# A change to a kernel

A Trainium2 kernel in Tile for eight cores. Each change is traced through the code before it is run; then its result is given, and at the end why.

## The inputs

From the reference program:

~~~python
kernel_name = 'mk_adaln_d1_jaxref_r8_7e01bd'
~~~

The reference program's inputs, by name, type and shape, before any split over the cores:

~~~text
L0_attn_x: bfloat16 [16, 256, 256]
L0_attn_w_qkv: bfloat16 [768, 256]
L0_attn_b_qkv: bfloat16 [768]
L0_attn_w_o: bfloat16 [256, 256]
L0_attn_b_o: bfloat16 [256]
L0_ffn_router_w: bfloat16 [8, 256]
L0_ffn_gate_w: bfloat16 [8, 512, 256]
L0_ffn_up_w: bfloat16 [8, 512, 256]
L0_ffn_down_w: bfloat16 [8, 256, 512]
L0_c: bfloat16 [16, 256]
L0_wmod: bfloat16 [256, 1536]
~~~

## The kernel

This version passes the check below.

~~~python
from concourse import mybir
from concourse.kernels.custom_comms.operand import get_peer_info
from concourse.libnrt import PhysicalAddress
from concourse.replica_groups import logical_to_physical_core_id
from concourse.masks import make_identity, make_upper_triangular
BF = mybir.dt.bfloat16
F32 = mybir.dt.float32
I32 = mybir.dt.int32
EN = mybir.EngineType
ACT = mybir.ActivationFunctionType
ALU = mybir.AluOpType
X = mybir.AxisListType.X
P = 128
E = 8
def input_shard_spec():
    rows = ("core_a", "core_b", "hbm")
    return {"L0_attn_x": (rows, None, None), "L0_c": (rows, None)}
def kernel(tc, ins, outs):
    nc = tc.nc
    V, S, G, T, SY = nc.vector, nc.scalar, nc.gpsimd, nc.tensor, nc.sync
    x, c = ins["L0_attn_x"], ins["L0_c"]
    wqkv, bqkv = ins["L0_attn_w_qkv"], ins["L0_attn_b_qkv"]
    wo, bo = ins["L0_attn_w_o"], ins["L0_attn_b_o"]
    rw, gw, uw, dw = (ins["L0_ffn_router_w"], ins["L0_ffn_gate_w"], ins["L0_ffn_up_w"], ins["L0_ffn_down_w"])
    wmod = ins["L0_wmod"]
    out = outs[0]
    with (
        tc.sbuf_pool(name="const", bufs=1) as cp,
        tc.sbuf_pool(name="work", bufs=2) as wp,
        tc.psum_pool(name="ps", bufs=2) as pp,
        tc.manual_schedule(engines={EN.PE, EN.Activation, EN.DVE, EN.Pool}),
    ):
        def ps(tag, dt=F32):
            return pp.tile([P, 512 if dt == F32 else 1024], dt, name=f"ps{tag}" + ("" if dt == F32 else "h"), tag=tag, bufs={"A": 4, "B": 2, "C": 2}[tag])
        x_sb = cp.tile([P, 4, 256], BF, name="x_sb")
        xv = x[:, :, :].rearrange("b (n p) d -> p (b n) d", p=P)
        SY.dma_start(out=x_sb[:, 0:2, :], in_=xv[:, 0:2, :])
        cT = cp.tile([P, 2, 2], BF, name="cT")
        S.dma_start(out=cT[:].rearrange("p b k -> p (b k)"), in_=c[:, :].rearrange("b (k p) -> p (b k)", p=P), allow_slow_non_contiguous=True)
        wm = [cp.tile([P, 2, 512], BF, name=f"wm{i}") for i in range(3)]
        wmv = wmod[:, :].rearrange("(k p) m -> p k m", p=P)
        S.dma_start(out=wm[0][:], in_=wmv[:, :, 0:512])
        SY.dma_start(out=x_sb[:, 2:4, :], in_=xv[:, 2:4, :])
        S.preload_act_table(ACT.Silu)
        wT = cp.tile([P, 2, 768], BF, name="wT")
        SY.dma_start_transpose(out=wT[:], in_=wqkv[:, :])
        rows = cp.tile([8, P], BF, name="rows")
        G.dma_start(out=rows[0:6, :], in_=bqkv[:].rearrange("(n p) -> n p", p=P))
        G.dma_start(out=rows[6:8, :], in_=bo[:].rearrange("(n p) -> n p", p=P))
        rw_n = cp.tile([8, 256], BF, name="rw_n")
        SY.dma_start(out=rw_n[:], in_=rw[:, :])
        wo_n = cp.tile([P, 2, 256], BF, name="wo_n")
        SY.dma_start(out=wo_n[:], in_=wo[:, :].rearrange("(k p) d -> p k d", p=P))
        for i in range(1, 3):
            S.dma_start(out=wm[i][:], in_=wmv[:, :, 512 * i : 512 * i + 512])
        gT, uT, dT = [], [], []
        for e in range(E):
            for lst, nm, src, shp in ((gT, "g", gw, [P, 2, 512]), (uT, "u", uw, [P, 2, 512]), (dT, "d", dw, [P, 4, 256])):
                t = cp.tile(shp, BF, name=f"{nm}T{e}")
                SY.dma_start_transpose(out=t[:], in_=src[e])
                lst.append(t)
        dz = cp.tile([P, 512], BF, name="dz")
        V.memset(dz[:], 0.0)
        def warm(dst, n):
            for _ in range(n):
                T.matmul(dst, lhsT=dz[:, 0:P], rhs=dz[:, 0 : dst.free_size()], start=True, stop=True, skip_group_check=True)
        pz = ps("B")
        warm(pz[:], 7)
        mhalf = cp.tile([P, 4], F32, name="mhalf")
        V.memset(mhalf[:], -0.5)
        ident = cp.tile([P, P], BF, name="ident")
        make_identity(nc, ident[:])
        upper = cp.tile([P, P], BF, name="upper")
        make_upper_triangular(nc, upper[:])
        slot = cp.tile([P, 1], F32, name="slot")
        sl32 = cp.tile([P, 1], I32, name="sl32")
        G.iota(sl32[:], [[1, 1]], base=1, channel_multiplier=1)
        io32 = cp.tile([P, P], I32, name="io32")
        G.iota(io32[:], [[1, P]], base=1, channel_multiplier=0)
        vp = [cp.tile([P, 2, 16, 17], BF, name=f"vp{b}") for b in range(2)]
        for b in range(2):
            V.memset(vp[b][:, :, :, 16:17], 1.0)
        onesq = cp.tile([P, P], BF, name="onesq")
        iota1 = cp.tile([P, P], BF, name="iota1")
        tri = cp.tile([P, 8, 8], F32, name="tri")
        half = cp.tile([P, 2], F32, name="half")
        iv = ident[:].rearrange("p (j n r) -> p n j r", n=2, r=16)
        V.memset(tri[:], 0.0)
        mone = cp.tile([P, 1], F32, name="mone")
        V.memset(mone[:], -1.0)
        V.memset(onesq[:], 1.0)
        eps = cp.tile([P, 1], F32, name="eps")
        V.memset(eps[:], 1e-5)
        hm = cp.tile([P, 2, 4], F32, name="hm")
        def half_masks():
            for n in range(2):
                V.tensor_reduce(hm[:, n, :], iv[:, n], X, ALU.add)
            V.tensor_reduce(half[:], hm[:], X, ALU.add)
        for e in range(1, 8):
            V.memset(tri[:, e, 0:e], 1e-30)
        scf = cp.tile([P, 2, 2], F32, name="scf")
        sch = cp.tile([P, 2, 2], BF, name="sch")
        scl = cp.tile([P, 2, 2], BF, name="scl")
        S.activation(scf[:], cT[:], ACT.Silu)
        S.preload_act_table_set("natural_log_exp_and_others")
        parts = [(k, s) for k in range(2) for s in (sch, scl)]
        def mod_part(i):
            pm = ps("A")
            for m in range(4):
                for n, (k, sc) in enumerate(parts):
                    T.matmul(pm[:, 2 * m : 2 * m + 2], lhsT=wm[i][:, k, 128 * m : 128 * m + 128], rhs=sc[:, :, k], start=n == 0, stop=n == 3)
            return pm
        def mod_copy(i, pm):
            md = cp.tile([P, 2, 2, 2], F32, name=f"mod{i}")
            V.tensor_copy(md[:], pm[:, 0:8].rearrange("p (w k b) -> p w k b", w=2, k=2))
            return md[:, 0], md[:, 1]
        c1 = cp.tile([P, 2, 2], F32, name="c1")
        gab = cp.tile([P, 2, 2, 2], F32, name="gab")
        gaa = cp.tile([P, 2, 2, 2], F32, name="gaa")
        gas = cp.tile([P, 2, 2, 2], F32, name="gas")
        ga = gab[:, 0]
        bcol = cp.tile([P, 4, 2, 2], F32, name="bcol")
        brow = cp.tile([16, P], F32, name="brow")
        bdram = nc.dram_tensor("brow_dram", [16 * P], F32)
        ident32 = cp.tile([P, P], F32, name="ident32")
        bc = cp.tile([P, 4, 2, 256], F32, name="bc")
        def mod_rest(mod1, mod2):
            (ga_r, sb), (cb, gb_r) = mod1, mod2
            for i, src in enumerate((ga_r, gb_r)):
                V.scalar_tensor_tensor(gaa[:, i], src, -1.0, src, ALU.mult, ALU.max)
                V.tensor_scalar(gas[:, i], src, 0.0, 2.0, ALU.is_ge, ALU.mult)
            V.tensor_scalar(gaa[:], gaa[:], 0.25, None, ALU.max)
            V.scalar_tensor_tensor(gab[:], gas[:], -1.0, gaa[:], ALU.add, ALU.mult)
        def mod_cols(mod1, mod2):
            sb, cb = mod1[1], mod2[0]
            dst = [bcol[:, n].rearrange("p b k -> p k b") for n in range(4)]
            V.tensor_scalar(dst[0], cb, 1.0, None, ALU.add)
            V.tensor_copy(dst[1], sb)
            mod_rest(mod1, mod2)
            V.tensor_copy(dst[2], gab[:, 1])
            V.reciprocal(dst[3], gab[:, 1])
        def mod_rows_a():
            T.transpose(spare[0:16, 0:P], bcol[:].rearrange("p n b k -> p (n b k)"), ident32[:])
            scale_wo(0)
        def mod_rows_b():
            V.tensor_copy(brow[:], spare[0:16, 0:P])
            G.dma_start(out=bdram[:].rearrange("(r p) -> r p", p=P), in_=brow[:])
            scale_wo(1)
            G.dma_start(out=bc[:].rearrange("p n b d -> p (n b d)"), in_=bdram[:].partition_broadcast(P))
        cols = cp.tile([P, 8], BF, name="cols")
        kb = cp.tile([P, 2], F32, name="kb")
        qb = cp.tile([P, 2], F32, name="qb")
        qbm = cp.tile([P, 2, 2], F32, name="qbm")
        bog = cp.tile([P, 2, 2], BF, name="bog")
        rT = cp.tile([P, 2, 8], BF, name="rT")
        woT = [cp.tile([P, 2, 256], BF, name=f"woT{b}") for b in range(2)]
        def bias_columns():
            pt = ps("C", BF)
            T.transpose(pt[:, 0:8], rows[:], ident[0:8, 0:8])
            V.tensor_copy(cols[:], pt[:, 0:8])
            V.tensor_copy(qb[:], cols[:, 0:2])
            V.tensor_copy(kb[:], cols[:, 2:4])
            V.tensor_tensor(qbm[:], qb[:].unsqueeze(1).to_broadcast([P, 2, 2]), half[:].unsqueeze(2).to_broadcast([P, 2, 2]), ALU.mult)
        wogs = [cp.tile([P, 2, 256], BF, name=f"wog{b}") for b in range(2)]
        def scale_wo(b):
            for k in range(2):
                G.tensor_scalar(wogs[b][:, k, :], wo_n[:, k, :], ga[:, k, b : b + 1], None, ALU.mult)
        def out_weights_a(b):
            wog = wogs[b]
            pt = ps("C", BF)
            for t in range(2):
                for k in range(2):
                    T.transpose(pt[:, 256 * t + 128 * k : 256 * t + 128 * k + 128], wog[:, k, 128 * t : 128 * t + 128], ident[:])
            V.tensor_copy(woT[b][:], pt[:, 0:512].rearrange("p (t e) -> p t e", t=2))
        def out_weights_b():
            pb = ps("C")
            for b in range(2):
                for m in range(2):
                    for k in range(2):
                        T.matmul(pb[:, 2 * m + b : 2 * m + b + 1], lhsT=woT[b][:, k, 128 * m : 128 * m + 128], rhs=cols[:, 4 + k : 5 + k], start=k == 0, stop=k == 1)
            bg = wp.tile([P, 2, 2], F32, name="bg")
            V.tensor_tensor(bg[:], ga, cols[:, 6:8].unsqueeze(2).to_broadcast([P, 2, 2]), ALU.mult)
            V.tensor_tensor(bog[:], bg[:], pb[:, 0:4].rearrange("p (m b) -> p m b", m=2), ALU.add)
            pr = ps("C", BF)
            for k in range(2):
                T.transpose(pr[:, 8 * k : 8 * k + 8], rw_n[:, 128 * k : 128 * k + 128], ident[0:8, 0:8])
            V.tensor_copy(rT[:], pr[:, 0:16].rearrange("p (k e) -> p k e", k=2))
        def rstd(mv, n, nm):
            rs = wp.tile([P, n], F32, name=f"rs{nm}")
            V.tensor_scalar(rs[:], mv[:, :, 1], 1e-5, None, ALU.add)
            G.tensor_tensor(rs[:], rs[:], mhalf[:, 0:n], ALU.pow)
            return rs
        hT = cp.tile([P, 2, 2, 256], BF, name="hT")
        mv1 = cp.tile([P, 4, 2], F32, name="mv1")
        hn1 = [cp.tile([P, 2, 256], BF, name=f"hn1{b}") for b in range(2)]
        rs1 = cp.tile([P, 4], F32, name="rs1")
        def norm1_a():
            st = wp.tile([P, 4, 6], F32, name="st1")
            for n in range(4):
                V.bn_stats(st[:, n, :], x_sb[:, n, :])
                if n == 1:
                    V.tensor_copy(sch[:], scf[:])
                    V.tensor_tensor(scl[:], scf[:], sch[:], ALU.subtract)
            for n in range(4):
                V.bn_aggr(mv1[:, n, :], st[:, n, :])
            S.activation(rs1[:], mv1[:, :, 1], ACT.Ln, bias=eps[:])
            S.activation(rs1[:], rs1[:], ACT.Exp, scale=-0.5)
            half_masks()
            V.tensor_copy(ident32[:], ident[:])
        def norm1_b():
            nb = wp.tile([P, 1], F32, name="nb")
            V.scalar_tensor_tensor(nb[:], mv1[:, 3, 0:1], -1.0, rs1[:, 3:4], ALU.mult, ALU.mult)
            S.activation(hn1[1][:, 1, :], x_sb[:, 3, :], ACT.Identity, bias=nb[:], scale=rs1[:, 3:4])
            for n in range(2):
                center1(n)
        def center1(n):
            V.tensor_scalar(hn1[n // 2][:, n % 2, :], x_sb[:, n, :], mv1[:, n, 0:1], rs1[:, n : n + 1], ALU.subtract, ALU.mult)
        def modulate1(b):
            pt = ps("C", BF)
            for k in range(2):
                for i in range(2):
                    T.transpose(pt[:, 256 * k + 128 * i : 256 * k + 128 * i + 128], hn1[b][:, i, 128 * k : 128 * k + 128], ident[:])
            for k in range(2):
                src = pt[:, 256 * k : 256 * k + 256]
                if b == 0:
                    S.activation(hT[:, k, b, :], src, ACT.Identity, bias=sa[:, k, b : b + 1], scale=c1[:, k, b : b + 1])
                else:
                    V.tensor_scalar(hT[:, k, b, :], src, c1[:, k, b : b + 1], sa[:, k, b : b + 1], ALU.mult, ALU.add)
        qT = cp.tile([P, 2, 2, 2, 256], BF, name="qT")
        kT = cp.tile([P, 2, 2, 256], BF, name="kT")
        pqk = {}
        def proj_mm(t, w):
            p_ = pqk[t, w] = ps("CB"[t])
            for k in range(2):
                T.matmul(p_[:], lhsT=wT[:, k, 256 * w + 128 * t : 256 * w + 128 * t + 128], rhs=hT[:, k, :, :], start=k == 0, stop=k == 1)
        def proj_k(t):
            pkv = pqk[t, 1][:].rearrange("p (b q) -> p b q", b=2)
            if t == 0:
                S.activation(kT[:, t], pkv, ACT.Identity, bias=kb[:, t : t + 1])
            else:
                V.tensor_scalar(kT[:, t], pkv, kb[:, t : t + 1], None, ALU.add)
        def proj_q(t, q_):
            pqv = pqk[t, 0][:].rearrange("p (b q) -> p b q", b=2)
            for n in range(2):
                V.tensor_scalar(qT[:, n, t, :, q_], pqv[:, :, q_], qb[:, t : t + 1], half[:, n : n + 1], ALU.add, ALU.mult)
        pvs = []
        def proj_v(b):
            pv = pvs[b]
            for i in range(2):
                for k in range(2):
                    T.matmul(pv[:, 256 * i : 256 * i + 256], lhsT=hT[:, k, b, 128 * i : 128 * i + 128], rhs=wT[:, k, 512:768], start=k == 0, stop=k == 1)
        def proj_v_evac():
            for b in range(2):
                V.tensor_copy(vp[b][:, :, :, 0:16], pvs[b][:].rearrange("p (i h r) -> p i h r", i=2, r=16))
        class Group:
            pass
        order = [8 * t + 4 * jj + 2 * j + n for t in range(2) for jj in range(2) for n in range(2) for j in range(2)]
        def scores(G_):
            G_.p = {}
            for a in range(8):
                b, heads = a // 4, order[4 * (a % 4) : 4 * (a % 4) + 4]
                scs = [ps("A") for j in range(2)]
                for kt in range(2):
                    for m, h in enumerate(heads):
                        t, j, n = h // 8, h % 8 // 2, h % 2
                        r = slice(32 * j, 32 * j + 32)
                        o = 256 * (m // 2) + 128 * kt
                        T.matmul(scs[m % 2][:, o : o + 128], lhsT=kT[r, t, b, 128 * kt : 128 * kt + 128], rhs=qT[r, n, t, b, 128 * G_.g : 128 * G_.g + 128], start=True, stop=True)
                for j, sc in enumerate(scs):
                    p_ = wp.tile([P, 2, 2, P], BF, name="pT", tag=f"pT{2 * a + j}", bufs=1)
                    S.activation(p_[:], sc[:].rearrange("p (m k q) -> p m k q", m=2, k=2), ACT.Exp, scale=0.25)
                    for m in range(2):
                        G_.p[b, heads[2 * m + j]] = p_[:, m]
                yield
        def weigh(G_):
            G_.po = [ps("B") for b in range(2)]
            yield
            for a in range(8):
                b = a // 4
                for h in order[4 * (a % 4) : 4 * (a % 4) + 4]:
                    for kt in range(2):
                        T.matmul(G_.po[b][:, 17 * h : 17 * h + 17], lhsT=G_.p[b, h][:, kt, :], rhs=vp[b][:, kt, h, :], start=kt == 0, stop=kt == 1, skip_group_check=True)
                yield
        def chain(G_, slow=False):
            g = G_.g
            ahead = slow or g == 0
            sfx = f"{g}" + ("s" if slow else "")
            evac = V.tensor_copy if ahead else S.copy
            def inputs(tag, last):
                po = ps(tag)
                for i in range(2):
                    T.matmul(po[:, 256 * i : 256 * i + 256], lhsT=ident[:], rhs=x_sb[:, 2 * i + g, :], start=i == 0, stop=False, skip_group_check=True)
                for i in range(2):
                    for k in range(2):
                        o = 256 * i + 128 * k
                        T.matmul(po[:, o : o + 128], lhsT=bog[:, k, i : i + 1].to_broadcast([P, P]), rhs=ident[:], start=False, stop=last, skip_group_check=True)
                return po
            G_.x1 = cp.tile([P, 2, 256], F32, name=f"x1{sfx}")
            po = inputs("C", not ahead)
            if not ahead:
                S.copy(G_.x1[:], po[:].rearrange("p (i d) -> p i d", i=2))
            yield
            on = wp.tile([P, 2, 16, 16], BF, name="on")
            G_.rc = cp.tile([P, 2, 16], F32, name=f"rc{sfx}")
            oT = wp.tile([P, 2, 2, P], BF, name="oT")
            G_.h2T = h2T = wp.tile([P, 2, 2, P], BF, name="h2T")
            hc = wp.tile([P, 2, 256], F32, name="hc")
            h2 = cp.tile([P, 2, 256], BF, name=f"h2{sfx}")
            st = wp.tile([P, 2, 6], F32, name="st")
            mv = wp.tile([P, 2, 2], F32, name="mv")
            rs = [None, None]
            x1 = po[:].rearrange("p (i d) -> p i d", i=2) if ahead else G_.x1[:]
            def heads(i):
                pov = G_.po[i][:, 0:272].rearrange("p (h r) -> p h r", r=17)
                V.reciprocal(G_.rc[:, i, :], pov[:, :, 16])
                V.tensor_tensor(on[:, i], pov[:, :, 0:16], G_.rc[:, i, :].unsqueeze(2).to_broadcast([P, 16, 16]), ALU.mult)
            def flip(dst, src):
                pt = ps("C", BF)
                for k in range(2):
                    T.transpose(pt[:, 128 * k : 128 * k + 128], src(k), ident[:])
                evac(dst, pt[:, 0:256].rearrange("p (k q) -> p k q", k=2))
            def project(i):
                for k in range(2):
                    T.matmul(po[:, 256 * i : 256 * i + 256], lhsT=oT[:, i, k, :], rhs=woT[i][:, k, :], start=not ahead and i == 0 and k == 0, stop=k == 1, skip_group_check=True)
            def stats(i):
                if not ahead:
                    V.tensor_tensor(G_.x1[:, i], G_.x1[:, i], po[:, 256 * i : 256 * i + 256], ALU.add)
                V.bn_stats(st[:, i, :], x1[:, i, :])
                V.bn_aggr(mv[:, i, :], st[:, i, :])
                rs[i] = rstd(mv[:, i : i + 1, :], 1, f"f{i}")
            def modulate(i):
                V.scalar_tensor_tensor(hc[:, i, :], x1[:, i, :], mv[:, i, 0:1], c1b[:, i, :], ALU.subtract, ALU.mult)
                V.scalar_tensor_tensor(h2[:, i, :], hc[:, i, :], rs[i][:], sbb[:, i, :], ALU.mult, ALU.add)
            heads(0)
            yield
            flip(oT[:, 0], lambda k: on[:, 0, 8 * k : 8 * k + 8, :])
            yield
            if not ahead:
                po = ps("B")
            project(0)
            yield
            stats(0)
            yield
            heads(1)
            yield
            flip(oT[:, 1], lambda k: on[:, 1, 8 * k : 8 * k + 8, :])
            yield
            project(1)
            yield
            modulate(0)
            yield
            stats(1)
            G_.x1_copy = lambda: S.copy(G_.x1[:], x1)
            if slow:
                G_.x1_copy()
            yield
            flip(h2T[:, 0], lambda k: h2[:, 0, 128 * k : 128 * k + 128])
            yield
            modulate(1)
            yield
            flip(h2T[:, 1], lambda k: h2[:, 1, 128 * k : 128 * k + 128])
            yield
            pl = ps("C")
            for i in range(2):
                for k in range(2):
                    T.matmul(pl[:, 8 * i : 8 * i + 8], lhsT=h2T[:, i, k, :], rhs=rT[:, k, :], start=k == 0, stop=k == 1)
            lg = pl[:, 0:16].rearrange("p (i e) -> p i e", i=2)
            yield
            mx = wp.tile([P, 2], F32, name="mx")
            pe = wp.tile([P, 2, 8], F32, name="pe")
            z = wp.tile([P, 2], F32, name="z")
            z9 = wp.tile([P, 2], F32, name="z9")
            q = wp.tile([P, 2, 8, 8], F32, name="cmpq")
            sx = wp.tile([P, 2, 8], F32, name="sx")
            mask = cp.tile([P, 2, 8], BF, name=f"mask{sfx}")
            w = cp.tile([P, 2, 8], F32, name=f"w{sfx}")
            sl = wp.tile([P, 2, 8], F32, name="sl")
            V.tensor_reduce(mx[:], lg, X, ALU.max)
            V.tensor_tensor(sl[:], lg, mx[:].unsqueeze(2).to_broadcast([P, 2, 8]), ALU.subtract)
            G_.pe, G_.z, G_.mask, G_.w = pe, z, mask, w
            si = wp.tile([P, 2, 8], F32, name="si")
            if ahead:
                S.activation(pe[:], sl[:], ACT.Exp)
                if slow:
                    S.preload_act_table(ACT.Silu)
            else:
                S.activation(si[:], sl[:], ACT.Silu, bias=mone[:])
            V.tensor_tensor(q[:], sl[:].unsqueeze(2).to_broadcast([P, 2, 8, 8]), sl[:].unsqueeze(3).to_broadcast([P, 2, 8, 8]), ALU.subtract)
            yield
            V.tensor_tensor(q[:], q[:], tri[:].unsqueeze(1).to_broadcast([P, 2, 8, 8]), ALU.add)
            if not ahead:
                V.scalar_tensor_tensor(pe[:], sl[:], -1.0, si[:], ALU.add, ALU.subtract)
                V.reciprocal(pe[:], pe[:])
                V.tensor_tensor(pe[:], si[:], pe[:], ALU.mult)
            for i in range(2):
                V.scalar_tensor_tensor(q[:, i], q[:, i], 0.0, pe[:, i].unsqueeze(1).to_broadcast([P, 8, 8]), ALU.is_gt, ALU.mult)
            V.tensor_reduce(z[:], pe[:], X, ALU.add)
            V.tensor_reduce(sx[:], q[:], X, ALU.add)
            V.tensor_scalar(z9[:], z[:], 0.9, None, ALU.mult)
            V.tensor_tensor(mask[:], sx[:], z9[:].unsqueeze(2).to_broadcast([P, 2, 8]), ALU.is_le)
            yield
            pc = ps("C")
            T.matmul(pc[:, 0:16], lhsT=upper[:], rhs=mask[:].rearrange("p i e -> p (i e)"), start=True, stop=False, skip_group_check=True)
            T.matmul(pc[:, 8:16], lhsT=onesq[:], rhs=mask[:, 0, :], start=False, stop=True, skip_group_check=True)
            if g == 0:
                warm(ps("A")[:, 0:256], 4)
            V.reciprocal(z[:], z[:])
            G_.pw = cp.tile([P, 2, 8, 2], F32, name=f"pw{g}")
            G_.pos, pw = (G_.pw[:, n].rearrange("p e i -> p i e") for n in range(2))
            V.tensor_tensor(pw, pe[:], z[:].unsqueeze(2).to_broadcast([P, 2, 8]), ALU.mult)
            V.tensor_tensor(G_.pos, pc[:, 0:16].rearrange("p (i e) -> p i e", i=2), mask[:], ALU.mult)
            sel = wp.tile([P, 2, E, P], BF, name="sel")
            G_.hg = cp.tile([P, 2, E, P], BF, name=f"hg{g}")
            yield
            def select(e2, eng=V, n=2):
                for i in range(2):
                    for e in range(e2, e2 + n):
                        eng.tensor_scalar(sel[:, i, e, :], iota1[:], G_.pos[:, i, e : e + 1], None, ALU.is_equal)
            def gather(e2, evac, n=2):
                pg = ps("C")
                m = 128 * n
                for k in range(2):
                    for i in range(2):
                        T.matmul(pg[:, m * k : m * k + m], lhsT=h2[:, i, 128 * k : 128 * k + 128], rhs=sel[:, i, e2 : e2 + n, :], start=i == 0, stop=i == 1)
                evac(G_.hg[:, :, e2 : e2 + n, :], pg[:, 0 : 2 * m].rearrange("p (k e s) -> p k e s", k=2, e=n))
            if ahead:
                for e in range(2):
                    select(e, n=1)
            else:
                for e in (0, 2):
                    select(e)
            for e2 in (4, 6):
                select(e2, G)
            yield
            if ahead:
                gather(0, S.copy, 1)
                gather(1, S.copy, 1)
            else:
                gather(0, S.copy)
            yield
            if ahead:
                select(2)
            yield
            for e2 in (2, 4, 6):
                gather(e2, S.copy)
                yield
        def spread(G_):
            G_.selT = cp.tile([P, E, 2, P], BF, name=f"selT{G_.g}")
            pt = ps("C")
            T.transpose(pt[0:32, 0:P], G_.pw[:].rearrange("p n e i -> p (n e i)"), ident32[:])
            row = wp.tile([32, P], BF, name="pwrow")
            S.copy(row[:], pt[0:32, 0:P])
            dram = nc.dram_tensor(f"pw_dram{G_.g}", [2, 16 * P], BF)
            SY.dma_start(out=dram[:, :].rearrange("n (r p) -> (n r) p", p=P), in_=row[:])
            wide = cp.tile([P, 2, E, 2, P], BF, name=f"pww{G_.g}")
            wv = wide[:].rearrange("p n e i q -> p n (e i q)")
            for o in range(0, 16 * P, 8 * P):
                for n in range(2):
                    SY.dma_start(out=wv[:, n, o : o + 8 * P], in_=dram[n, o : o + 8 * P].partition_broadcast(P))
            yield
            for o in range(0, E, 2):
                V.scalar_tensor_tensor(G_.selT[:, o : o + 2], wide[:, 0, o : o + 2], slot[:], wide[:, 1, o : o + 2], ALU.is_equal, ALU.mult)
                yield
        def ffn(gs):
            todo = [(G_, e) for G_ in gs for e in range(E)]
            hs, ys = {}, {}
            def up(n):
                G_, e = todo[n]
                pgu = []
                for wt in (gT[e], uT[e]):
                    pg = ps("A")
                    for m in range(4):
                        for k in range(2):
                            T.matmul(pg[:, 128 * m : 128 * m + 128], lhsT=wt[:, k, 128 * m : 128 * m + 128], rhs=G_.hg[:, k, e, :], start=k == 0, stop=k == 1)
                    pgu.append(pg)
                return pgu
            def glu(n, pgu):
                sg = wp.tile([P, 512], BF, name="sg", bufs=3)
                hs[n] = wp.tile([P, 512], BF, name="hh", bufs=3)
                S.activation(sg[:], pgu[0][:], ACT.Silu)
                V.tensor_tensor(hs[n][:], sg[:], pgu[1][:], ALU.mult)
            def down(n):
                G_, e = todo[n]
                po = ps("A")
                for m in range(4):
                    T.matmul(po[:, 0:256], lhsT=hs[n][:, 128 * m : 128 * m + 128], rhs=dT[e][:, m, :], start=m == 0, stop=m == 3)
                ys[n] = wp.tile([P, 256], BF, name="y", bufs=8)
                S.copy(ys[n][:], po[:, 0:256])
            def scatter(n):
                G_, e = todo[n]
                if e == 0 and not G_.g:
                    G_.acc = ps("B")
                for i in range(2):
                    T.matmul(G_.acc[:, 256 * i : 256 * i + 256], lhsT=G_.selT[:, e, i, :], rhs=ys[n][:], start=e == 0 and i == 0 and not G_.g, stop=e == E - 1, skip_group_check=True)
                if e == E - 1:
                    G_.out = [cp.tile([P, 256], BF, name=f"mine{G_.g}{i}") for i in range(2)]
                    fo = wp.tile([P, 2, 256], F32, name="fo")
                    accv = G_.acc[:].rearrange("p (i d) -> p i d", i=2)
                    for i in range(2):
                        if G_.g:
                            V.tensor_tensor(G_.out[i][:], accv[:, i], gbb[:, i], ALU.mult)
                        else:
                            V.tensor_tensor(fo[:, i], accv[:, i], gbb[:, i], ALU.mult)
                            V.tensor_tensor(G_.out[i][:], fo[:, i], G_.x1[:, i], ALU.add)
            def scatters():
                for n in range(len(todo)):
                    scatter(n)
                    yield
            def experts():
                for n in range(len(todo) + 1):
                    if n < len(todo):
                        pgu = up(n)
                    yield
                    if n < len(todo):
                        glu(n, pgu)
                    yield
                    if n >= 1:
                        down(n - 1)
                    yield
            return experts(), scatters()
        flag = cp.tile([1, 16], F32, name="flag")
        flags = cp.tile([1, 8, 16], F32, name="flags")
        low = cp.tile([1, 1], F32, name="low")
        lowi = cp.tile([1, 1], I32, name="lowi")
        def guard(G_):
            ok = wp.tile([P, 2, 16], F32, name="ok")
            mn = wp.tile([P, 2], F32, name="mn")
            mb = wp.tile([P, 1], BF, name="mb")
            V.tensor_scalar(ok[:], G_.rc[:], 1e30, None, ALU.is_le)
            V.scalar_tensor_tensor(ok[:], G_.rc[:], 1e-30, ok[:], ALU.is_ge, ALU.mult)
            V.tensor_reduce(mn[:, 0:1], ok[:].rearrange("p i h -> p (i h)"), X, ALU.min)
            V.tensor_reduce(mn[:, 1:2], G_.pw[:, 0].rearrange("p e i -> p (e i)"), X, ALU.max)
            V.scalar_tensor_tensor(mb[:], mn[:, 1:2], 128.0, mn[:, 0:1], ALU.is_le, ALU.mult)
            yield
            pf = ps("C")
            T.matmul(pf[0:1, 0:1], lhsT=mb[:], rhs=onesq[:, 0:1], start=True, stop=True)
            V.tensor_copy(flag[:, 8 * G_.g : 8 * G_.g + 8], pf[0:1, 0:1].to_broadcast([1, 8]))
            yield
        def share():
            with tc.collective(replica_groups=[list(range(8))], shared_outs=[flags[:]], sems=1) as cc:
                (recv,) = cc.sems
                inc = cc.remote_dma_broadcast_einops(flags[:], flag[:], remote_sem=recv, repeat="R p f -> S p R f")
                cc.wait_inc(recv, inc, acquire=[flags[:]])
            yield
        def decide(gs):
            V.tensor_reduce(low[:], flags[:].rearrange("p r f -> p (r f)"), X, ALU.min)
            V.tensor_copy(lowi[:], low[:])
            v = nc.values_load(lowi[:], engines=[EN.PE, EN.Activation, EN.DVE, EN.Pool], min_val=0, max_val=128, skip_runtime_bounds_check_because="only compared with a constant")
            with tc.If(v < 128):
                for G_ in gs:
                    safe(G_)
                    send_again(G_)
        def safe(G_):
            F_ = Group()
            g = F_.g = G_.g
            F_.po = [ps("A") for b in range(2)]
            S.preload_act_table(ACT.Exp)
            for b in range(2):
                for h in range(16):
                    t, j, n = h // 8, h % 8 // 2, h % 2
                    r = slice(32 * j, 32 * j + 32)
                    sc = ps("A")
                    T.matmul(sc[:, 0:256], lhsT=qT[r, n, t, b, 128 * g : 128 * g + 128], rhs=kT[r, t, b, :], start=True, stop=True)
                    mx = wp.tile([P, 1], F32, name="smx")
                    V.tensor_reduce(mx[:], sc[:, 0:256], X, ALU.max)
                    V.tensor_scalar(mx[:], mx[:], -0.25, None, ALU.mult)
                    p_ = wp.tile([P, 256], BF, name="sp")
                    S.activation(p_[:], sc[:, 0:256], ACT.Exp, scale=0.25, bias=mx[:])
                    pt = ps("C", BF)
                    for kt in range(2):
                        T.transpose(pt[:, 128 * kt : 128 * kt + 128], p_[:, 128 * kt : 128 * kt + 128], ident[:])
                    pT = wp.tile([P, 256], BF, name="spT")
                    V.tensor_copy(pT[:], pt[:, 0:256])
                    for kt in range(2):
                        T.matmul(F_.po[b][:, 17 * h : 17 * h + 17], lhsT=pT[:, 128 * kt : 128 * kt + 128], rhs=vp[b][:, kt, h, :], start=kt == 0, stop=kt == 1, skip_group_check=True)
            ch = chain(F_, slow=True)
            for _ in range(16):
                next(ch)
            V.reciprocal(F_.z[:], F_.z[:])
            V.tensor_tensor(F_.w[:], F_.pe[:], F_.z[:].unsqueeze(2).to_broadcast([P, 2, 8]), ALU.mult)
            V.tensor_tensor(F_.w[:], F_.w[:], F_.mask[:], ALU.mult)
            acc = wp.tile([P, 2, 256], F32, name="fo")
            for e in range(E):
                hh = wp.tile([P, 4, 256], BF, name="shh", tag="hc")
                for m in range(4):
                    pg = ps("A")
                    for n, wt in enumerate((gT[e], uT[e])):
                        for k in range(2):
                            T.matmul(pg[:, 256 * n : 256 * n + 256], lhsT=wt[:, k, 128 * m : 128 * m + 128], rhs=F_.h2T[:, :, k, :], start=k == 0, stop=k == 1)
                    sg = wp.tile([P, 256], BF, name="ssg")
                    S.activation(sg[:], pg[:, 0:256], ACT.Silu)
                    V.tensor_tensor(hh[:, m, :], sg[:], pg[:, 256:512], ALU.mult)
                for i in range(2):
                    py = ps("A")
                    for m in range(4):
                        T.matmul(py[:, 0:256], lhsT=hh[:, m, 128 * i : 128 * i + 128], rhs=dT[e][:, m, :], start=m == 0, stop=m == 3)
                    if e == 0:
                        V.tensor_scalar(acc[:, i], py[:, 0:256], F_.w[:, i, e : e + 1], None, ALU.mult)
                    else:
                        V.scalar_tensor_tensor(acc[:, i], py[:, 0:256], F_.w[:, i, e : e + 1], acc[:, i], ALU.mult, ALU.add)
            for i in range(2):
                V.tensor_tensor(acc[:, i], acc[:, i], gbb[:, i], ALU.mult)
                V.tensor_tensor(G_.out[i][:], acc[:, i], F_.x1[:, i], ALU.add)
        ov = out[:, :, :].rearrange("(r b) (g p) d -> g p r b d", r=8, p=P)
        def to_rank(arm, r, dst):
            base = arm.logical - arm.logical % 8
            src, to = (PhysicalAddress.from_phys(logical_to_physical_core_id(base + n), node_id=arm.node_id_4) for n in (r, dst))
            return get_peer_info(src, to)
        def send(G_):
            g = G_.g
            with tc.collective(replica_groups=[list(range(8))], shared_outs=[e[:] for e in G_.every], sems=2, alternate_barrier_sems=True) as cc:
                for arm in tc.SwitchCoreId(engines=[EN.Pool], n=128):
                    rank = arm.logical % 8
                    for i, every in enumerate(G_.every):
                        to = to_rank(arm, rank, 0)
                        cc.remote_dma(every[:, rank, :], G_.out[i][:], remote_sem=cc.sems[i], pid=to.peer_pid, routing_id=to.peer_routing_id, dma_engine_mask=to.peer_dma_mask)
                    if rank == 0:
                        inc = sum(to_rank(arm, r, 0).peer_dma_mask.bit_count() for r in range(8))
                        for i, every in enumerate(G_.every):
                            cc.wait_inc(cc.sems[i], inc, acquire=[every[:]])
            for i, every in enumerate(G_.every):
                eng = (SY, SY) if g == 0 else (SY, S)
                for h in range(2):
                    eng[h].dma_start(out=ov[g, :, 4 * h : 4 * h + 4, i], in_=every[:, 4 * h : 4 * h + 4, :])
            yield
        def send_again(G_):
            for i, every in enumerate(G_.every):
                with tc.collective(replica_groups=[list(range(8))], shared_outs=[every[:]], sems=1) as cc:
                    (recv,) = cc.sems
                    inc = cc.remote_dma_broadcast_einops(every[:], G_.out[i][:], remote_sem=recv, repeat="R p f -> S p R f")
                    cc.wait_inc(recv, inc, acquire=[every[:]])
                G.dma_start(out=ov[G_.g, :, :, i], in_=every[:])
        def consts():
            V.tensor_copy(iota1[:], io32[:])
            V.tensor_copy(slot[:], sl32[:])
        def weave(plan, **gens):
            done = dict.fromkeys(gens, -1)
            for word in plan.split():
                name, _, n = word.partition(".")
                for _ in range(int(n) - done[name] if n else 1):
                    next(gens[name])
                    done[name] += 1
        groups = [Group(), Group()]
        for g, G_ in enumerate(groups):
            G_.g = g
        norm1_a()
        warm(pz[:, 0:256], 4)
        pm0 = mod_part(0)
        norm1_b()
        sa, ca = mod_copy(0, pm0)
        V.tensor_scalar(c1[:], ca, 1.0, None, ALU.add)
        center1(2)
        bias_columns()
        warm(pz[:, 0:256], 4)
        modulate1(0)
        pm1 = mod_part(1)
        modulate1(1)
        warm(pz[:, 0:256], 3)
        pm2 = mod_part(2)
        mod1, mod2 = mod_copy(1, pm1), mod_copy(2, pm2)
        mod_cols(mod1, mod2)
        spare = ps("A")
        proj_mm(0, 1)
        proj_mm(0, 0)
        proj_k(0)
        proj_q(0, slice(0, 128))
        def setup():
            proj_mm(1, 1)
            mod_rows_a()
            pvs.extend([ps("C")])
            yield
            proj_mm(1, 0)
            proj_k(1)
            mod_rows_b()
            proj_q(1, slice(0, 128))
            yield
            proj_v(0)
            for t in range(2):
                proj_q(t, slice(128, 256))
            yield
            pvs.append(ps("C"))
            proj_v(1)
            proj_v_evac()
            yield
            out_weights_a(0)
            yield
            out_weights_a(1)
            yield
            out_weights_b()
            consts()
            for G_ in groups:
                G_.every = [cp.tile([P, 8, 256], BF, name=f"every{G_.g}{i}") for i in range(2)]
                for every in G_.every:
                    G.memset(every[:], 0.0)
            yield
        def residual(G_):
            xg = wp.tile([P, 2, 256], F32, name="xg", tag="fo")
            parts_ = [wp.tile([P, 2, 256], BF, name=f"xg{n}", tag=f"pT{n}", bufs=1) for n in range(2)]
            G.tensor_tensor(xg[:], G_.x1[:], igb, ALU.mult)
            yield
            S.copy(parts_[0][:], xg[:])
            G.tensor_tensor(parts_[1][:], xg[:], parts_[0][:], ALU.subtract)
            yield
            G_.acc = ps("B")
            for n, xp in enumerate(parts_):
                T.matmul(G_.acc[:], lhsT=ident[:], rhs=xp[:].rearrange("p i d -> p (i d)"), start=n == 0, stop=False, skip_group_check=True)
            yield
        def load_silu():
            S.preload_act_table(ACT.Silu)
            yield
        def copy_x1(G_):
            G_.x1_copy()
            yield
        def keep_warm(dst):
            while True:
                warm(dst() if callable(dst) else dst, 1)
                yield
        experts, scatters = ffn(groups)
        c1b, sbb, gbb, igb = (bc[:, n] for n in range(4))
        weave(
            "S.0 u u A0.0 u u S.1 A0.1 u u A0.2 S.2 A0.3 S.3 A0.4 W0.0 w w S.4 A0.5 W0.2 w S.5 A0.6 W0.4 S.6 K0.0 K0.1 A0.7 W0.5 K0.2 "
            "w A1.0 K0.3 W0.7 K0.4 W0.8 K0.5 W1.0 A1.1 A1.2 v K0.6 v v K0.7 K0.8 v v W1.1 K0.9 A1.3 v v W1.2 K0.10 K1.0 A1.4 K0.11 v "
            "v W1.3 K0.12 A1.5 W1.4 K1.1 v v K0.13 v C0 K0.14 K1.2 A1.6 W1.5 K1.3 v v K0.15 K1.4 A1.7 L0 W1.6 v v W1.7 W1.8 K0.17 "
            "B0.0 K0.19 F.0 K1.5 F.1 K0.20 K1.6 F.3 F.4 K1.7 F.5 K1.9 F.7 Q.0 K1.11 F.8 F.10 B0.2 K0.21 Q.1 F.11 K1.12 F.13 K1.14 "
            "K0.22 F.14 K1.15 F.16 F.17 F.18 K1.16 R.1 Q.2 F.19 F.20 K1.17 B0.4 F.22 B1.0 K1.18 F.23 R.3 K1.19 F.25 X.0 Y.0 K1.20 "
            "F.26 R.5 F.28 B1.2 F.29 R.6 F.31 X.1 Y.1 Z B1.4 F.32 R.7 O0 K1.21 F.34 F.35 R.8 K1.22 F.37 F.38 R.9 F.40 F.41 R.11 F.43 "
            "F.44 R.12 F.46 F.47 R.13 F.49 F.50 R.15 O1 ",
            A0=scores(groups[0]), A1=scores(groups[1]), W0=weigh(groups[0]), W1=weigh(groups[1]),
            K0=chain(groups[0]), K1=chain(groups[1]), F=experts, R=scatters, S=setup(), L0=load_silu(), C0=copy_x1(groups[0]), X=guard(groups[0]), Y=guard(groups[1]), Z=share(), O0=send(groups[0]), O1=send(groups[1]), B0=spread(groups[0]), B1=spread(groups[1]), Q=residual(groups[1]), u=keep_warm(lambda: pvs[0][:, 0:240]), w=keep_warm(lambda: groups[0].po[1][:, 272:512]), v=keep_warm(lambda: groups[1].po[1][:, 272:512]),
        )
        decide(groups)
~~~

## The check

Each version is built for the chip and then run in the instruction-level simulator with its race detector on. The run must end, and the outputs must be finite and agree with the reference within bounds. A version can fail by a data race, a semaphore race, a deadlock, NaN or inf, wrong values, a read of memory that it has not written, or a refusal by the build. The simulator fills memory that was never written with NaN and refuses most reads of bytes that still belong to an earlier tile. Tile gives a tile its slot at its first write; tiles of one tag take their slots in the order in which the code first writes them, while other ready work may be reordered; a deadlock over slots is found when the kernel is built.

## Change 1, to the kernel above

~~~diff
--- before.py
+++ after.py
@@ -260,17 +260,16 @@
             for a in range(8):
                 b, heads = a // 4, order[4 * (a % 4) : 4 * (a % 4) + 4]
                 scs = [ps("A") for j in range(2)]
-                for kt in range(2):
-                    for m, h in enumerate(heads):
+                for kt, (m, h) in ((kt, mh) for n in range(2) for kt in range(2) for mh in list(enumerate(heads))[2 * n : 2 * n + 2]):
                         t, j, n = h // 8, h % 8 // 2, h % 2
                         r = slice(32 * j, 32 * j + 32)
-                        o = 256 * (m // 2) + 128 * kt
-                        T.matmul(scs[m % 2][:, o : o + 128], lhsT=kT[r, t, b, 128 * kt : 128 * kt + 128], rhs=qT[r, n, t, b, 128 * G_.g : 128 * G_.g + 128], start=True, stop=True)
-                for j, sc in enumerate(scs):
-                    p_ = wp.tile([P, 2, 2, P], BF, name="pT", tag=f"pT{2 * a + j}", bufs=1)
-                    S.activation(p_[:], sc[:].rearrange("p (m k q) -> p m k q", m=2, k=2), ACT.Exp, scale=0.25)
-                    for m in range(2):
-                        G_.p[b, heads[2 * m + j]] = p_[:, m]
+                        o = 256 * (m % 2) + 128 * kt
+                        T.matmul(scs[m // 2][:, o : o + 128], lhsT=kT[r, t, b, 128 * kt : 128 * kt + 128], rhs=qT[r, n, t, b, 128 * G_.g : 128 * G_.g + 128], start=True, stop=True)
+                for n, sc in enumerate(scs):
+                    p_ = wp.tile([P, 2, 2, P], BF, name="pT", tag=f"pT{2 * a + n}", bufs=1)
+                    S.activation(p_[:], sc[:].rearrange("p (j k q) -> p j k q", j=2, k=2), ACT.Exp, scale=0.25)
+                    for j in range(2):
+                        G_.p[b, heads[2 * n + j]] = p_[:, j]
                 yield
         def weigh(G_):
             G_.po = [ps("B") for b in range(2)]
@@ -718,13 +717,13 @@
         experts, scatters = ffn(groups)
         c1b, sbb, gbb, igb = (bc[:, n] for n in range(4))
         weave(
-            "S.0 u u A0.0 u u S.1 A0.1 u u A0.2 S.2 A0.3 S.3 A0.4 W0.0 w w S.4 A0.5 W0.2 w S.5 A0.6 W0.4 S.6 K0.0 K0.1 A0.7 W0.5 K0.2 "
-            "w A1.0 K0.3 W0.7 K0.4 W0.8 K0.5 W1.0 A1.1 A1.2 v K0.6 v v K0.7 K0.8 v v W1.1 K0.9 A1.3 v v W1.2 K0.10 K1.0 A1.4 K0.11 v "
-            "v W1.3 K0.12 A1.5 W1.4 K1.1 v v K0.13 v C0 K0.14 K1.2 A1.6 W1.5 K1.3 v v K0.15 K1.4 A1.7 L0 W1.6 v v W1.7 W1.8 K0.17 "
-            "B0.0 K0.19 F.0 K1.5 F.1 K0.20 K1.6 F.3 F.4 K1.7 F.5 K1.9 F.7 Q.0 K1.11 F.8 F.10 B0.2 K0.21 Q.1 F.11 K1.12 F.13 K1.14 "
-            "K0.22 F.14 K1.15 F.16 F.17 F.18 K1.16 R.1 Q.2 F.19 F.20 K1.17 B0.4 F.22 B1.0 K1.18 F.23 R.3 K1.19 F.25 X.0 Y.0 K1.20 "
-            "F.26 R.5 F.28 B1.2 F.29 R.6 F.31 X.1 Y.1 Z B1.4 F.32 R.7 O0 K1.21 F.34 F.35 R.8 K1.22 F.37 F.38 R.9 F.40 F.41 R.11 F.43 "
-            "F.44 R.12 F.46 F.47 R.13 F.49 F.50 R.15 O1 ",
+            "S.0 u u A0.0 u u S.1 A0.1 u u A0.2 S.2 A0.3 S.3 A0.4 W0.0 w w S.4 A0.5 W0.2 w w S.5 A0.6 W0.4 w S.6 w K0.0 K0.1 A0.7 "
+            "W0.5 w K0.2 w A1.0 K0.3 W0.7 K0.4 W0.8 K0.5 A1.1 W1.0 K0.6 v v v K0.7 A1.2 W1.1 v K0.8 K0.9 v v K0.10 A1.3 W1.2 v v "
+            "K0.11 A1.4 v v W1.3 v K0.12 v A1.5 K0.13 C0 K0.14 v v W1.4 v v A1.6 W1.5 K1.0 v v v K0.15 A1.7 L0 W1.6 v v W1.7 v v W1.8 "
+            "K0.17 B0.0 K0.19 F.0 K1.1 F.1 K0.20 K1.2 F.3 F.4 K1.3 K1.4 K1.5 F.5 K1.6 F.6 K1.7 K1.9 F.7 Q.0 K1.11 F.8 F.10 B0.2 K0.21 "
+            "Q.1 F.11 K1.12 F.13 K1.14 K0.22 F.14 K1.15 F.16 F.17 F.18 K1.16 R.1 Q.2 F.19 F.20 K1.17 B0.4 F.22 B1.0 K1.18 F.23 R.3 "
+            "K1.19 F.25 X.0 Y.0 K1.20 F.26 R.5 F.28 B1.2 F.29 R.6 F.31 X.1 Y.1 Z B1.4 F.32 R.7 O0 K1.21 F.34 F.35 R.8 K1.22 F.37 F.38 "
+            "R.9 F.40 F.41 R.11 F.43 F.44 R.12 F.46 F.47 R.13 F.49 F.50 R.15 O1 ",
             A0=scores(groups[0]), A1=scores(groups[1]), W0=weigh(groups[0]), W1=weigh(groups[1]),
             K0=chain(groups[0]), K1=chain(groups[1]), F=experts, R=scatters, S=setup(), L0=load_silu(), C0=copy_x1(groups[0]), X=guard(groups[0]), Y=guard(groups[1]), Z=share(), O0=send(groups[0]), O1=send(groups[1]), B0=spread(groups[0]), B1=spread(groups[1]), Q=residual(groups[1]), u=keep_warm(lambda: pvs[0][:, 0:240]), w=keep_warm(lambda: groups[0].po[1][:, 272:512]), v=keep_warm(lambda: groups[1].po[1][:, 272:512]),
         )
~~~

### Trace

1. The diff, hunk by hunk.
   - Hunk 1, `scores`: the loop over `kt` and heads becomes one generator ordered by n, then kt, then pair. The target moves from `scs[m % 2]` to `scs[m // 2]`, and the offset from `256 * (m // 2)` to `256 * (m % 2)`. The Exp tile is indexed by n instead of j (tags `pT{2 * a + n}`), with axis j inside it. Tag "A" (4 banks) is touched.
   - Hunk 2, the `weave` plan: more `w` and `v` fillers, K0 steps pulled earlier, K1.0 to K1.6 pushed later, and A1 and W1 steps shifted. Tags "B", "C" and `pT*` are touched.

2. The generator's variables. `for n in range(2) for kt in range(2) for mh in list(enumerate(heads))[2 * n : 2 * n + 2]` runs in its own scope, so the body's `t, j, n = h // 8, ...` cannot disturb the slice. For a = 0 the order is (kt, m) = (0,0), (0,1), (1,0), (1,1), then (0,2), (0,3), (1,2), (1,3). This gives eight matmuls, each (m, kt) once.

3. Head values. `order` has t outermost, then jj, n, j. For a = 0 (t=0, jj=0), the heads are 0, 2, 1, 3, so m = 2n + j. For a = 1 (jj=1) they are 4, 6, 5, 7. For a = 7 (b=1, t=1, jj=1) they are 12, 14, 13, 15.

4. Do the values still land under the right name? Head m goes to `scs[m // 2]` at columns 256*(m%2) + 128*kt. For m = 3, kt = 1 that is `scs[1]`, columns 384 to 511. The Exp reads `"p (j k q) -> p j k q"`, so j has stride 256 and k has stride 128. Then `G_.p[b, heads[2 * n + j]] = p_[:, j]` names head 3 from n=1, j=1. `weigh` reads `G_.p[b, h][:, kt, :]`. The layout agrees, so finite values would be correct if the writes landed.

5. Which array rows does each matmul use? In the body, `j = h % 8 // 2` and `r = slice(32 * j, 32 * j + 32)` cut both `kT[r, ...]` and `qT[r, n, ...]`. Each contraction covers 32 partitions, so it occupies a row tile starting at 32*j. For a = 0, heads 0 and 1 use rows 0 to 31, and heads 2 and 3 use rows 32 to 63. For a = 1 the row tiles are 64 and 96; for a = 7, heads 12, 13 use 64 and heads 14, 15 use 96.

6. Which bank does each row tile write, before and after?
   - Before: `scs[m % 2]` is indexed by the pair's j. For a = 0, `scs[0]` received heads 0 and 1, both on row tile 0; `scs[1]` received heads 2 and 3, both on row tile 32. One bank, one row tile.
   - After: `scs[m // 2]` is indexed by n. `scs[0]` receives heads 0 and 2, row tiles 0 and 32. `scs[1]` receives heads 1 and 3, again row tiles 0 and 32.
   
   Each `ps("A")` tile is [P, 512] fp32, 2 KiB per partition: exactly one bank.

7. Can two such matmuls be in flight together? The first two issued for a = 0 are:
   - head 0, kt=0: row tile 0, bank `scs[0]`, columns 0 to 127;
   - head 2, kt=0: row tile 32, bank `scs[0]`, columns 256 to 383.
   
   They are adjacent on the PE queue, nothing stands between them, and both write all 128 output partitions, hence all four quadrants. The Trainium skill, on TensorE matmul, says matmuls on distinct row groups run concurrently, starting about 4 ns apart. Could in-order completion save it? That orders the starts and ends, not the interval in which both stream into PSUM. The skill's PSUM page says different row tiles may not access one bank at the same time, that software must prevent it, and that two row-tile writes into one bank × quadrant raise a collision (measured at 4 or more columns per matmul; here there are 128).

8. Does anything generated keep them apart? Dependencies between two TensorE instructions in one tile give queue order only, which does not suffice across row tiles. The columns are disjoint. No semaphore, engine change or full-array matmul comes between them. All four matmuls of each half alternate between the two row tiles in one bank: 0, 32, 0, 32 for a = 0; 64, 96, 64, 96 for a = 1 and a = 7. The conflict recurs in all eight steps of both groups.

9. Is the boundary n=0 to n=1 affected? Head 2, kt=1 in `scs[0]` is followed by head 1, kt=0 in `scs[1]`: different banks, harmless. The fault lies within each half.

10. Plan, tags `pT*` with bufs=1. A1.0 rewrites pT0 and pT1 after W0.1, their reader. A1.1 comes after W0.8, so later steps have their group 0 readers issued. W1.2 needs A1.1, W1.3 follows A1.4, W1.5 follows A1.6, and W1.7 and W1.8 follow A1.7. The order closes.

11. Plan, filler writes. `w` writes `groups[0].po[1][:, 272:512]`; heads end at 17*16 = 272. Its `start=True` clears the bank's bits, but each head's kt pair is issued without a filler inside, so no open sum is cut. `v` behaves likewise in group 1, and its last use is before W1.8, well before K1.5 reads `po[1]`.

12. Plan, tag "B": K1.3 takes `ps("B")` after K1.1 has read group 1's `po[0]`; `po[1]` is read at K1.5; Q.2's accumulator comes after that. Tag "C": K0's `po` holds one slot until C0, before K0.14, and K1.0 comes after C0. `x1_copy` is set at K0.9, before C0. K0.14's Exp precedes L0. No slot cycle appears.

13. Weighing. The plan changes hold up, and the score mapping is consistent. The fault is the bank choice `scs[m // 2]`, which places concurrent row tiles in one PSUM bank from A0.0 onward on every schedule, since PE order is fixed. The forecast is that the race check reports a PSUM bank conflict between two score matmuls.

Verdict before the run: it fails with a data race (chance of passing: 5 in 100).

### Result

The version failed with a data race.

~~~text
concourse.bass_interp.WorkerRaceCondition: Worker process crashed during simulation: 1 (exit code 1), 2 (exit code 1), 3 (exit code 1), 4 (exit code 1), 5 (exit code 1), 6 (exit code 1), 7 (exit code 1), 8 (exit code 1)
Worker 1 raised bass_rust.PsumBankConflict: PSUM bank conflict (core 0): PE WRITE(psA_398) and the earlier PE WRITE(psA_398) both use PSUM bank 2, partitions 0-31, and nothing orders them: the earlier instruction is PE instruction #169 and engine PE is only synchronized with PE instructions through #158. PSUM collision: two Tensor Engine matmuls from different row tiles (stationary operands at SBUF partitions 0 and 32, tiling mode 32x128) write the same PSUM bank quadrant (partitions 0-127 and 0-127) without ordering. The PE array runs different row tiles of one tiling mode concurrently; on tr [cut]
Prior Instruction I-400 :  PE Matmult wait:S[DVE_88]>=54 out=[dt.float32@psA_398_set:[[512, 128], [1, 128]]] in=[dt.bfloat16@qT_251_set:[[2048, 32], [1, 128]], dt.bfloat16@kT_252_set:[[1024, 32], [1, 128]]] start_tensor_calc=True stop_tensor_calc=True tile_size=(32, 128) tile_position=(0, 0) ldweights=False  layer=timed_kernel
Current Instruction I-401 :  PE Matmult out=[dt.float32@psA_398_set+256:[[512, 128], [1, 128]]] in=[dt.bfloat16@qT_251_set+65536:[[2048, 32], [1, 128]], dt.bfloat16@kT_252_set+32768:[[1024, 32], [1, 128]]] start_tensor_calc=True stop_tensor_calc=True tile_size=(32, 128) tile_position=(32, 0) ldweights=False  layer=timed_kernel
Prior Instruction Traceback:
File "kernel.py", line 719, in kernel
weave(
File "kernel.py", line 640, in weave
next(gens[name])
File "kernel.py", line 267, in scores
T.matmul(scs[m // 2][:, o : o + 128], lhsT=kT[r, t, b, 128 * kt : 128 * kt + 128], rhs=qT[r, n, t, b, 128 * G_.g : 128 * G_.g + 128], start=True,
~~~

## Trying a fix

Step 6 found it: `scs[m // 2]` gives the prior I-400 (head 0, tile_position (0, 0)) and the current I-401 (head 2, (32, 0), offset +256) one bank, psA_398. The repair selects the bank by row tile, `m % 2`, and keeps the new matmul order and plan.

~~~diff
--- before.py
+++ after.py
@@ -264,11 +264,11 @@
                         t, j, n = h // 8, h % 8 // 2, h % 2
                         r = slice(32 * j, 32 * j + 32)
-                        o = 256 * (m % 2) + 128 * kt
-                        T.matmul(scs[m // 2][:, o : o + 128], lhsT=kT[r, t, b, 128 * kt : 128 * kt + 128], rhs=qT[r, n, t, b, 128 * G_.g : 128 * G_.g + 128], start=True, stop=True)
-                for n, sc in enumerate(scs):
-                    p_ = wp.tile([P, 2, 2, P], BF, name="pT", tag=f"pT{2 * a + n}", bufs=1)
-                    S.activation(p_[:], sc[:].rearrange("p (j k q) -> p j k q", j=2, k=2), ACT.Exp, scale=0.25)
-                    for j in range(2):
-                        G_.p[b, heads[2 * n + j]] = p_[:, j]
+                        o = 256 * (m // 2) + 128 * kt
+                        T.matmul(scs[m % 2][:, o : o + 128], lhsT=kT[r, t, b, 128 * kt : 128 * kt + 128], rhs=qT[r, n, t, b, 128 * G_.g : 128 * G_.g + 128], start=True, stop=True)
+                for j, sc in enumerate(scs):
+                    p_ = wp.tile([P, 2, 2, P], BF, name="pT", tag=f"pT{2 * a + j}", bufs=1)
+                    S.activation(p_[:], sc[:].rearrange("p (n k q) -> p n k q", n=2, k=2), ACT.Exp, scale=0.25)
+                    for n in range(2):
+                        G_.p[b, heads[2 * n + j]] = p_[:, n]
                 yield
         def weigh(G_):
~~~

Each score bank now receives one row tile only: heads 0 and 1 from rows 0 to 31, heads 2 and 3 from rows 32 to 63, and likewise at 64 and 96. The Exp layout and head names follow the bank. No tile or byte is added. The untried part is the new plan, whose orders for tags A, B, C and `pT*` close on a recount; a fault there that the first one hid is the remaining risk. Chance of passing: 90 in 100.

The patched version passed the check.

The run confirms that one row tile per score bank closes the fault and that the kept plan passes with it; the patched version was not run on a chip. The patch cures the fault and adds no wait. It gives up filling one bank in each half of the matmuls: both banks now fill across both halves. In change 1 without this patch, swapping the last two loops of `order` would also give each bank one row tile; that was not run.

## Why change 1 failed

The rule is in the message and on the PSUM page of the Trainium skill: different row tiles may not write one bank quadrant concurrently, and software must keep them apart. Queue order on PE does not. Before the change, `scs[m % 2]` gave each score tile the heads of one row tile, and that choice of bank protected these lines.

On a chip the pair would be a fault too: the skill page measured error 1004 for such pairs at 4 or more columns per matmul, and here there are 128 (this kernel on a chip: not run).

The trace in hindsight. The forecast was right. Steps 5 to 8 decided it, and the message prints exactly the pair that step 7 names. The result settles the question in step 8, whether anything generated separates the pair. Steps 10 to 12 on the plan are not settled by the failing run, which stopped at the first score matmuls; the patched version leaves the plan string as the change wrote it, and it passed. The trace named no second fault, and none showed.

To carry over. When a change regroups matmuls with contractions of fewer than 128 partitions into PSUM tiles, list the row tile, the bank and the output quadrants of every pair of one tiling mode that can be in flight together: each quadrant of a bank should receive only one row tile unless a wait or an explicit drain separates them, even where the columns are disjoint.
